# Attention block: score matmuls contract over all 128 partitions, with zero-padded query tiles per head half

A Trainium2 kernel in raw Bass, reviewed for correctness before it was run.

## The reference

~~~python
import numpy as np
import jax
import jax.numpy as jnp
def _softmax(x, axis=-1):
    return jax.nn.softmax(x, axis=axis)
def _gelu(x):
    return jax.nn.gelu(x, approximate=True)
def _silu(x):
    return jax.nn.silu(x)
def _sigmoid(x):
    return jax.nn.sigmoid(x)
def _layernorm(x, axis=-1, eps=1e-05):
    m = jnp.mean(x, axis=axis, keepdims=True)
    v = jnp.var(x, axis=axis, keepdims=True)
    return (x - m) / jnp.sqrt(v + eps)
def _scatter_add(tgt, idx, src, axis=0):
    return tgt.at[idx].add(src)
def _segment_sum(src, seg, n):
    return jax.ops.segment_sum(src, seg, n)
kernel_name = 'mk_prb_d1_jaxref_r8_773d7e'
def setup_inputs(seed: int=0):
    np.random.seed(seed)
    _w = jnp.asarray
    def _L0_attn_setup():
        import jax, jax.numpy as jnp
        import numpy as np
        import math
        N_HEADS = 16
        DIM = 128
        B, S = (2, 256)
        def _split_heads(x, n_heads):
            b, s, d = x.shape
            dh = d // n_heads
            return x.reshape(b, s, n_heads, dh).transpose(0, 2, 1, 3)
        key = jax.random.key(seed)
        ks = jax.random.split(key, 9)
        std = 0.02
        inp = {'query': jax.random.normal(ks[0], (B, S, DIM), dtype=jnp.float32), 'mask': jnp.ones((B, S), dtype=jnp.int64), 'q_w': jax.random.normal(ks[1], (DIM, DIM), dtype=jnp.float32) * std, 'q_b': jnp.zeros((DIM,), dtype=jnp.float32), 'k_w': jax.random.normal(ks[2], (DIM, DIM), dtype=jnp.float32) * std, 'k_b': jnp.zeros((DIM,), dtype=jnp.float32), 'v_w': jax.random.normal(ks[3], (DIM, DIM), dtype=jnp.float32) * std, 'v_b': jnp.zeros((DIM,), dtype=jnp.float32), 'out_w': jax.random.normal(ks[4], (DIM, DIM), dtype=jnp.float32) * std, 'out_b': jnp.zeros((DIM,), dtype=jnp.float32)}
        return inp
    _L0_attn_in = _L0_attn_setup()
    def _L0_ffn_setup():
        import jax, jax.numpy as jnp
        import numpy as np
        B, S, D_MODEL, D_FF, E, R, TOP_K = (4, 256, 128, 512, 8, 16, 2)
        key = jax.random.key(seed)
        ks = jax.random.split(key, 9)
        sd = 1.0 / np.sqrt(D_MODEL)
        return {'hidden_states': jax.random.normal(ks[0], (B, S, D_MODEL), jnp.float32), 'wi': jax.random.normal(ks[1], (D_FF, D_MODEL), jnp.float32) * sd, 'bi': jax.random.normal(ks[2], (D_FF,), jnp.float32) * 0.01, 'wo': jax.random.normal(ks[3], (D_MODEL, D_FF), jnp.float32) * (1.0 / np.sqrt(D_FF)), 'bo': jax.random.normal(ks[4], (D_MODEL,), jnp.float32) * 0.01, 'lora_A': jax.random.normal(ks[5], (E, R, D_MODEL), jnp.float32) * sd, 'lora_B': jax.random.normal(ks[6], (E, D_FF, R), jnp.float32) * 0.02, 'gate_w': jax.random.normal(ks[7], (E, D_MODEL), jnp.float32) * sd, 'gate_b': jax.random.normal(ks[8], (E,), jnp.float32) * 0.01}
    _L0_ffn_in = _L0_ffn_setup()
    _d = {'L0_attn_query': _L0_attn_in['query'], 'L0_attn_mask': _L0_attn_in['mask'], 'L0_attn_q_w': _L0_attn_in['q_w'], 'L0_attn_q_b': _L0_attn_in['q_b'], 'L0_attn_k_w': _L0_attn_in['k_w'], 'L0_attn_k_b': _L0_attn_in['k_b'], 'L0_attn_v_w': _L0_attn_in['v_w'], 'L0_attn_v_b': _L0_attn_in['v_b'], 'L0_attn_out_w': _L0_attn_in['out_w'], 'L0_attn_out_b': _L0_attn_in['out_b'], 'L0_ffn_wi': _L0_ffn_in['wi'], 'L0_ffn_bi': _L0_ffn_in['bi'], 'L0_ffn_wo': _L0_ffn_in['wo'], 'L0_ffn_bo': _L0_ffn_in['bo'], 'L0_ffn_lora_A': _L0_ffn_in['lora_A'], 'L0_ffn_lora_B': _L0_ffn_in['lora_B'], 'L0_ffn_gate_w': _L0_ffn_in['gate_w'], 'L0_ffn_gate_b': _L0_ffn_in['gate_b']}
    _x0 = _d['L0_attn_query']
    _d['L0_attn_query'] = jax.random.normal(jax.random.fold_in(jax.random.key(seed), 1), (2, 2048, 128), dtype=_x0.dtype)
    del _x0
    return _d
def reference(L0_attn_query, L0_attn_mask, L0_attn_q_w, L0_attn_q_b, L0_attn_k_w, L0_attn_k_b, L0_attn_v_w, L0_attn_v_b, L0_attn_out_w, L0_attn_out_b, L0_ffn_wi, L0_ffn_bi, L0_ffn_wo, L0_ffn_bo, L0_ffn_lora_A, L0_ffn_lora_B, L0_ffn_gate_w, L0_ffn_gate_b):
    def _L0_attn_ref(query, mask, q_w, q_b, k_w, k_b, v_w, v_b, out_w, out_b):
        import jax, jax.numpy as jnp
        import numpy as np
        import math
        N_HEADS = 16
        DIM = 128
        B, S = (2, 256)
        def _split_heads(x, n_heads):
            b, s, d = x.shape
            dh = d // n_heads
            return x.reshape(b, s, n_heads, dh).transpose(0, 2, 1, 3)
        b, s, d = query.shape
        h = N_HEADS
        dh = d // h
        scale = math.sqrt(dh)
        q = _split_heads(query @ q_w.T + q_b, h) / scale
        k = _split_heads(query @ k_w.T + k_b, h)
        v = _split_heads(query @ v_w.T + v_b, h)
        scores = jnp.einsum('bhqd,bhkd->bhqk', q, k)
        attn = jax.nn.softmax(scores.astype(jnp.float32), axis=-1).astype(query.dtype)
        ctx = jnp.einsum('bhqk,bhkd->bhqd', attn, v)
        ctx = ctx.transpose(0, 2, 1, 3).reshape(b, s, d)
        out = ctx @ out_w.T + out_b
        return out
    def _L0_ffn_ref(hidden_states, wi, bi, wo, bo, lora_A, lora_B, gate_w, gate_b):
        import jax, jax.numpy as jnp
        import numpy as np
        B, S, D_MODEL, D_FF, E, R, TOP_K = (4, 256, 128, 512, 8, 16, 2)
        logits = jnp.einsum('bsd,ed->bse', hidden_states, gate_w) + gate_b
        scores = jax.nn.softmax(logits, axis=-1)
        top_v, top_i = jax.lax.top_k(scores, TOP_K)
        val_sum = top_v.sum(axis=-1)
        out = jnp.zeros_like(hidden_states)
        for e in range(E):
            count = (top_i == e).sum(axis=-1).astype(hidden_states.dtype)
            gate = count * val_sum
            inter = jnp.einsum('bsd,fd->bsf', hidden_states, wi) + bi + jnp.einsum('bsr,fr->bsf', jnp.einsum('bsd,rd->bsr', hidden_states, lora_A[e]), lora_B[e])
            h = jax.nn.relu(inter)
            expert_out = jnp.einsum('bsf,df->bsd', h, wo) + bo
            out = out + gate[..., None] * expert_out
        return out
    x = L0_attn_query
    xn = _layernorm(x, axis=-1)
    x = x + _L0_attn_ref(xn, L0_attn_mask, L0_attn_q_w, L0_attn_q_b, L0_attn_k_w, L0_attn_k_b, L0_attn_v_w, L0_attn_v_b, L0_attn_out_w, L0_attn_out_b) + _L0_ffn_ref(xn, L0_ffn_wi, L0_ffn_bi, L0_ffn_wo, L0_ffn_bo, L0_ffn_lora_A, L0_ffn_lora_B, L0_ffn_gate_w, L0_ffn_gate_b)
    return x
_drawn_inputs = setup_inputs
def setup_inputs(seed=0):
    import zlib
    import numpy as np
    out = dict(_drawn_inputs(seed))
    spreads = {'L0_attn_q_b': (0.0, 0.8),
     'L0_attn_k_b': (0.0, 0.8),
     'L0_attn_v_b': (0.0, 0.466),
     'L0_attn_out_b': (0.0, 0.1)}
    factors = {'L0_attn_q_w': 8.0,
     'L0_attn_k_w': 8.0,
     'L0_attn_v_w': 8.0,
     'L0_attn_out_w': 3.511,
     'L0_ffn_bi': 8.0,
     'L0_ffn_bo': 6.355,
     'L0_ffn_gate_b': 8.0}
    for name, (base, spread) in spreads.items():
        noise = np.random.default_rng([zlib.crc32(name.encode()), seed]).standard_normal(out[name].shape)
        drawn = base * np.exp(spread * noise) if base else spread * noise
        out[name] = jnp.asarray(drawn.astype(out[name].dtype))
    for name, factor in factors.items():
        out[name] = (out[name] * factor).astype(out[name].dtype)
    return out
~~~

## The kernel before

This version passed the check below.

~~~python
from contextlib import ExitStack
import concourse.bass as bass
from concourse import mybir
F32 = mybir.dt.float32
BF16 = mybir.dt.bfloat16
ALU = mybir.AluOpType
ACT = mybir.ActivationFunctionType
AX = mybir.AxisListType
P = 128
D = 128
H = 16
DH = D // H
B = 2
S = 2048
T = B * S
E, R = 8, 16
F = 512
FC = F // P
G = 512
GT = G // P
NG = T // G
EPS = 1e-5
SCALE = float(DH) ** -0.5
NPART = 3
Q_PART = (0, 0, 0, 1, 1, 2)
K_PART = (0, 1, 2, 0, 1, 0)
NSLOT = len(Q_PART)
DOTS = NSLOT * DH
ROWS = DOTS + NPART
HG = 4
NHG = H // HG
QC = S // G
NCH = B * NHG * QC
KT = S // P
KC = S // G
TILES = KT * HG
MAXOPS = 2 * KT
LEAD = 5
VW = DH + 1
W3 = D + E + E * R
LINKS = 19
class Chain:
    def __init__(self, engine, sem):
        self.engine, self.sem, self.base, self.n = engine, sem, 0, 0
    def link(self, ins):
        self.n += 1
        ins.then_inc(self.sem, 1)
        self.engine.wait_ge(self.sem, self.base + self.n)
def tokens_block(nc, io, keep):
    with ExitStack() as ctx:
        sb = lambda name, shape, dt=F32: ctx.enter_context(nc.sbuf_tensor(name, shape, dt))
        ps = lambda name, shape: ctx.enter_context(nc.psum_tensor(name, shape, F32))
        sem = lambda name: ctx.enter_context(nc.semaphore(name))
        x, ident, v_aug, y_tok = keep["x"], keep["ident"], keep["v_aug"], keep["y_tok"]
        wq, wk = sb("wq", [P, D]), sb("wk", [P, D])
        w3 = sb("w3", [P, W3])
        wi, lora_b, wo = sb("wi", [P, F]), sb("lora_b", [P, F]), sb("wo", [P, FC, D])
        qb, kb, qbs, bi = sb("qb", [P, 1]), sb("kb", [P, 1]), sb("qbs", [P, 1]), sb("bi", [P, FC])
        vb_row, gb_row, bo_row, ob_row = sb("vb_row", [P, D]), sb("gb_row", [P, E]), sb("bo_row", [P, D]), sb("ob_row", [P, D])
        bo2_row, rank_w = sb("bo2_row", [P, D]), sb("rank_w", [P, E])
        stats, mv, rstd = sb("stats", [P, GT, 6]), sb("mv", [P, GT, 2]), sb("rstd", [P, GT])
        var_eps, eps, minus_half = sb("var_eps", [P, GT]), sb("eps", [P, GT]), sb("minus_half", [P, GT])
        xn = sb("xn", [P, GT, D])
        xnT = [sb(f"xnT{i}", [P, G]) for i in range(2)]
        qk32, rest = sb("qk32", [P, 2, G]), sb("rest", [P, 2, G])
        parts = sb("parts", [P, 2, NPART, G], BF16)
        raw = sb("raw", [P, GT, W3])
        lg, ex, sc, sc2, eq = (sb(n, [P, GT, E]) for n in ("lg", "ex", "sc", "sc2", "eq"))
        mask = [sb(f"mask{s}", [P, GT, E]) for s in range(2)]
        mx, sm, m1, m2, wmax = (sb(n, [P, GT]) for n in ("mx", "sm", "m1", "m2", "wmax"))
        vs = [sb(f"vs{i}", [P, GT]) for i in range(2)]
        am = [sb(f"am{s}", [P, GT, E * R]) for s in range(2)]
        amT = [[sb(f"amT{i}{s}", [P, G]) for s in range(2)] for i in range(2)]
        xob = [sb(f"xob{i}", [P, GT, D]) for i in range(2)]
        hs = [[sb(f"hs{f}{s}", [P, G]) for s in range(2)] for f in range(2)]
        hT = sb("hT", [P, FC, G])
        y1, y2 = sb("y1", [P, GT, D]), sb("y2", [P, GT, D])
        psA = ps("psA", [P, G])
        psQK = ps("psQK", [P, 2, G])
        psV = ps("psV", [P, 2, G])
        psZ = ps("psZ", [P, 2, G])
        psY = ps("psY", [P, GT, D])
        x_first, x_rest, w_loaded, consts = sem("x_first"), sem("x_rest"), sem("w_loaded"), sem("consts")
        stats_ready, rstd_ready, xn_ready = sem("stats_ready"), sem("rstd_ready"), sem("xn_ready")
        xnT_turned, xnT_ready, qk_ps = sem("xnT_turned"), sem("xnT_ready"), sem("qk_ps")
        qk32_ready, hi_ready, rest_ready, mid_ready, parts_ready = (
            sem("qk32_ready"), sem("hi_ready"), sem("rest_ready"), sem("mid_ready"), sem("parts_ready"))
        parts_stored = sem("parts_stored")
        vga_ps, raw_copied, lg_ready, ex_ready, masks_ready = (
            sem("vga_ps"), sem("raw_copied"), sem("lg_ready"), sem("ex_ready"), sem("masks_ready"))
        v_kept, xob_ready, am_ready, amT_turned, amT_ready = (
            sem("v_kept"), sem("xob_ready"), sem("am_ready"), sem("amT_turned"), sem("amT_ready"))
        z_ready, z_read, z_used, h_added, y_ps, y_read, y_done = (
            sem("z_ready"), sem("z_read"), sem("z_used"), sem("h_added"), sem("y_ps"), sem("y_read"), sem("y_done"))
        dve_link, pool_link = sem("dve_link"), sem("pool_link")
        passed = sem("passed")
        NW = 15
        NCONST = 7 + E
        def schedule(project, experts, masked):
            def step(g, par, first=False, last=False):
                project(g, par, first, last)
                if not first:
                    experts(g - 1, 1 - par)
                masked(g, par, first, last)
            return step
        def run(engine, step, experts, before_loop=None, per_pair=0, chain=None):
            step(0, 0, first=True)
            base = chain.n if chain else 0
            with engine.Fori(0, (NG - 2) // 2) as i:
                if chain:
                    chain.base, chain.n = i * per_pair + base, 0
                step(2 * i + 1, 1)
                step(2 * i + 2, 0)
            if chain:
                assert chain.n == per_pair, chain.n
                chain.base, chain.n = base + per_pair * ((NG - 2) // 2), 0
            step(NG - 1, 1, last=True)
            experts(NG - 1, 1)
        block = ctx.enter_context(nc.Block())
        @block.sync
        def _(sp):
            sp.dma_start(x[:, 0:GT, :], io["x"][:, 0:GT, :]).then_inc(x_first, 16)
            for dst, src in ((wq, io["q_wT"]), (wk, io["k_wT"]), (w3[:, 0:D], io["v_wT"]), (w3[:, D:D + E], io["gate_wT"]),
                             (w3[:, D + E:W3], io["lora_AT"]), (qb, io["q_b"]), (kb, io["k_b"])):
                sp.dma_start(dst if isinstance(dst, bass.AP) else dst[:], src).then_inc(w_loaded, 16)
            sp.dma_start(vb_row[:], io["v_b"].partition_broadcast(P)).then_inc(w_loaded, 16)
            sp.dma_start(gb_row[:], io["gate_b"].partition_broadcast(P)).then_inc(w_loaded, 16)
            sp.dma_start(bo_row[:], io["bo"].partition_broadcast(P)).then_inc(w_loaded, 16)
            sp.dma_start(ob_row[:], io["out_b"].partition_broadcast(P)).then_inc(w_loaded, 16)
            sp.dma_start(x[:, GT:, :], io["x"][:, GT:, :]).then_inc(x_rest, 16)
            sp.dma_start(wi[:], io["wiT"]).then_inc(w_loaded, 16)
            sp.dma_start(bi[:], io["bi"]).then_inc(w_loaded, 16)
            sp.dma_start(lora_b[:], io["lora_BT"]).then_inc(w_loaded, 16)
            sp.dma_start(wo[:], io["woT"]).then_inc(w_loaded, 16)
            with sp.Fori(0, NG) as g:
                sp.wait_ge(parts_ready, g + 1)
                sp.sem_inc(passed, 1)
                for qk in range(2):
                    dst = io["scratch"][qk, :, bass.ds(g // QC, 1), :, bass.ds(g % QC * G, G)]
                    sp.dma_start(dst.rearrange("s b c t -> c (b s) t"), parts[:, qk, :, :]).then_inc(parts_stored, 16)
            sp.wait_ge(parts_stored, 32 * NG)
        @block.gpsimd
        def _(pool):
            pool.memset(ident[:], 0.0).then_inc(consts, 1)
            pool.wait_ge(consts, 1)
            pool.affine_select(out=ident[:], in_=ident[:], compare_op=ALU.not_equal, fill=1.0, base=0,
                               pattern=[[-1, P]], channel_multiplier=1).then_inc(consts, 1)
            pool.memset(v_aug[:, :, :, DH:VW], 1.0).then_inc(consts, 1)
            pool.memset(minus_half[:], -0.5).then_inc(consts, 1)
            pool.memset(eps[:], EPS).then_inc(consts, 1)
            for e in range(E):
                pool.memset(rank_w[:, e:e + 1], float(E - e)).then_inc(consts, 1)
            pool.wait_ge(w_loaded, 16 * NW)
            pool.tensor_scalar(bo2_row[:], bo_row[:], 2.0, None, ALU.mult).then_inc(consts, 1)
            pool.tensor_scalar(qbs[:], qb[:], SCALE, None, ALU.mult).then_inc(consts, 1)
            def norm(g):
                pool.wait_ge(stats_ready, g + 1)
                pool.tensor_tensor(var_eps[:], mv[:, :, 1], eps[:], ALU.add).then_inc(pool_link, 1)
                pool.wait_ge(pool_link, g + 1)
                pool.tensor_tensor(rstd[:], var_eps[:], minus_half[:], ALU.pow).then_inc(rstd_ready, 1)
            def project(g, par, first, last):
                if first:
                    pool.wait_ge(x_first, 16)
                else:
                    pool.wait_ge(x_rest, 16)
                    pool.wait_ge(y_done, g)
                xg = x[:, bass.ds(g * GT, GT), :]
                pool.tensor_tensor(xob[par][:], xg, ob_row[:].unsqueeze(1).broadcast_to([P, GT, D]),
                                   ALU.add).then_inc(xob_ready, 1)
                if not last:
                    norm(g + 1)
                pool.wait_ge(raw_copied, 4 * g + 4)
                vdst = v_aug[:, bass.ds(g // QC * NHG, NHG), bass.ds(g % QC * GT * HG, GT * HG), 0:DH]
                for j in range(GT):
                    pool.tensor_tensor(vdst[:, :, j * HG:(j + 1) * HG, :],
                                       raw[:, j, 0:D].rearrange("p (u h d) -> p u h d", u=NHG, d=DH),
                                       vb_row[:].rearrange("p (u h d) -> p u h d", u=NHG, d=DH),
                                       ALU.add).then_inc(v_kept, 1)
            def experts(g, par):
                pass
            def masked(g, par, first, last):
                pool.wait_ge(masks_ready, g + 1)
                if not first:
                    pool.wait_ge(amT_turned, g)
                for s in range(2):
                    pool.tensor_tensor(am[s][:].rearrange("p j (e r) -> p j e r", r=R),
                                       raw[:, :, D + E:W3].rearrange("p j (e r) -> p j e r", r=R),
                                       mask[s][:].unsqueeze(3).broadcast_to([P, GT, E, R]), ALU.mult).then_inc(am_ready, 1)
            pool.wait_ge(consts, NCONST)
            norm(0)
            run(pool, schedule(project, experts, masked), experts)
        @block.vector
        def _(dve):
            chain = Chain(dve, dve_link)
            link = chain.link
            bc = lambda a, n=E: a.unsqueeze(2).broadcast_to([P, GT, n])
            def norm(g, first=False):
                if first:
                    dve.wait_ge(x_first, 16)
                else:
                    dve.wait_ge(x_rest, 16)
                    dve.wait_ge(xnT_turned, g)
                for j in range(GT):
                    ins = dve.bn_stats(stats[:, j, :], x[:, bass.ds(g * GT + j, 1), :].rearrange("p a d -> p (a d)"))
                link(ins)
                dve.sem_inc(passed, 1)
                for j in range(GT):
                    ins = dve.bn_aggr(mv[:, j, :], stats[:, j, :])
                ins.then_inc(stats_ready, 1)
                dve.wait_ge(rstd_ready, g + 1)
                for j in range(GT):
                    ins = dve.tensor_scalar(xn[:, j, :], x[:, bass.ds(g * GT + j, 1), :].rearrange("p a d -> p (a d)"),
                                            mv[:, j, 0:1], rstd[:, j:j + 1], ALU.subtract, ALU.mult)
                ins.then_inc(xn_ready, 1)
            def project(g, par, first, last):
                dve.wait_ge(hi_ready, g + 1)
                dve.tensor_tensor(rest[:], qk32[:], parts[:, :, 0, :], ALU.subtract).then_inc(rest_ready, 1)
                dve.wait_ge(mid_ready, g + 1)
                dve.tensor_tensor(parts[:, :, 2, :], rest[:], parts[:, :, 1, :], ALU.subtract).then_inc(parts_ready, 1)
                dve.wait_ge(raw_copied, 4 * g + 4)
                if first:
                    dve.wait_ge(consts, NCONST)
                link(dve.tensor_tensor(lg[:], raw[:, :, D:D + E], gb_row[:].unsqueeze(1).broadcast_to([P, GT, E]), ALU.add))
                link(dve.tensor_reduce(mx[:], lg[:], AX.X, ALU.max))
                dve.tensor_tensor(lg[:], lg[:], bc(mx[:]), ALU.subtract).then_inc(lg_ready, 1)
                dve.wait_ge(ex_ready, g + 1)
                link(dve.tensor_reduce(sm[:], ex[:], AX.X, ALU.add))
                link(dve.reciprocal(sm[:], sm[:]))
                link(dve.tensor_tensor(sc[:], ex[:], bc(sm[:]), ALU.mult))
                ranks = rank_w[:].unsqueeze(1).broadcast_to([P, GT, E])
                src, best = sc, m1
                for s in range(2):
                    link(dve.tensor_reduce(best[:], src[:], AX.X, ALU.max))
                    link(dve.tensor_tensor(eq[:], src[:], bc(best[:]), ALU.is_equal))
                    link(dve.tensor_tensor(eq[:], eq[:], ranks, ALU.mult))
                    link(dve.tensor_reduce(wmax[:], eq[:], AX.X, ALU.max))
                    if s == 0:
                        if not first:
                            dve.wait_ge(am_ready, 2 * g)
                        link(dve.tensor_tensor(mask[0][:], eq[:], bc(wmax[:]), ALU.is_equal))
                        link(dve.scalar_tensor_tensor(out=sc2[:], in0=mask[0][:], scalar=-2.0, in1=sc[:],
                                                      op0=ALU.mult, op1=ALU.add))
                        src, best = sc2, m2
                link(dve.tensor_tensor(vs[par][:], m1[:], m2[:], ALU.add))
                dve.tensor_tensor(mask[1][:], eq[:], bc(wmax[:]), ALU.is_equal).then_inc(masks_ready, 1)
            def experts(g, par):
                for f in range(FC):
                    dve.wait_ge(z_read, 8 * g + 2 * f + 4)
                    if f == 0:
                        dve.wait_ge(y_ps, g + 1)
                    dve.tensor_tensor(hT[:, f, :], hs[f % 2][0][:], hs[f % 2][1][:], ALU.add).then_inc(h_added, 1)
                dve.wait_ge(y_ps, g + 2)
                link(dve.tensor_tensor(y1[:], psY[:], bo2_row[:].unsqueeze(1).broadcast_to([P, GT, D]), ALU.add))
                dve.sem_inc(y_read, 1)
                link(dve.tensor_tensor(y2[:], y1[:], vs[par][:].unsqueeze(2).broadcast_to([P, GT, D]), ALU.mult))
                dve.wait_ge(xob_ready, g + 1)
                dve.tensor_tensor(y_tok[:, bass.ds(g * GT, GT), :], y2[:], xob[par][:], ALU.add).then_inc(y_done, 1)
            def masked(g, par, first, last):
                if not last:
                    norm(g + 1)
            dve.sem_inc(h_added, 2)
            dve.sem_inc(y_read, 1)
            dve.sem_inc(y_done, 1)
            norm(0, first=True)
            run(dve, schedule(project, experts, masked), experts, per_pair=2 * LINKS, chain=chain)
        @block.scalar
        def _(act):
            def project(g, par, first, last):
                act.wait_ge(xnT_turned, g + 1)
                if first:
                    act.wait_ge(consts, NCONST)
                    act.wait_ge(w_loaded, 16 * NW)
                else:
                    act.wait_ge(z_used, g)
                act.copy(xnT[par][:], psA[:]).then_inc(xnT_ready, 1)
                act.wait_ge(qk_ps, g + 1)
                if not first:
                    act.wait_ge(parts_ready, g)
                act.activation(qk32[:, 0, :], psQK[:, 0, :], ACT.Identity, bias=qbs[:, 0:1], scale=SCALE)
                act.activation(qk32[:, 1, :], psQK[:, 1, :], ACT.Identity, bias=kb[:, 0:1]).then_inc(qk32_ready, 1)
                act.wait_ge(qk32_ready, g + 1)
                if not first:
                    act.wait_ge(parts_stored, 32 * g)
                act.copy(parts[:, :, 0, :], qk32[:]).then_inc(hi_ready, 1)
                if not first:
                    act.wait_ge(v_kept, 4 * g)
                    act.wait_ge(lg_ready, g)
                for j in range(GT):
                    act.wait_ge(vga_ps, 4 * g + j + 1)
                    if j == 0 and not first:
                        act.wait_ge(am_ready, 2 * g)
                    act.copy(raw[:, j, :], psV[:, j % 2, 0:W3]).then_inc(raw_copied, 1)
                    if j == 1:
                        act.wait_ge(rest_ready, g + 1)
                        act.copy(parts[:, :, 1, :], rest[:]).then_inc(mid_ready, 1)
                act.wait_ge(lg_ready, g + 1)
                act.activation(ex[:], lg[:], ACT.Exp).then_inc(ex_ready, 1)
            def experts(g, par):
                for f in range(FC):
                    act.wait_ge(h_added, 4 * g + f + 1)
                    for s in range(2):
                        act.wait_ge(z_ready, 8 * g + 2 * f + s + 1)
                        act.activation(hs[f % 2][s][:], psZ[:, s, :], ACT.Relu, bias=bi[:, f:f + 1]).then_inc(z_read, 1)
            def masked(g, par, first, last):
                for s in range(2):
                    act.wait_ge(amT_turned, g + 1)
                    ins = act.copy(amT[par][s][:], psV[:, s, :])
                ins.then_inc(amT_ready, 1)
            act.sem_inc(z_read, 2)
            run(act, schedule(project, experts, masked), experts)
        @block.tensor
        def _(pe):
            def project(g, par, first, last):
                pe.wait_ge(xn_ready, g + 1)
                if first:
                    pe.wait_ge(consts, NCONST)
                    pe.wait_ge(w_loaded, 16 * NW)
                else:
                    pe.wait_ge(xnT_ready, g)
                for j in range(GT):
                    mm = pe.transpose(psA[:, j * P:(j + 1) * P], xn[:, j, :], ident[:])
                mm.then_inc(xnT_turned, 1)
                pe.wait_ge(xnT_ready, g + 1)
                if not first:
                    pe.wait_ge(hi_ready, g)
                pe.matmul(psQK[:, 0, :], wq[:], xnT[par][:], start=True, stop=True)
                pe.matmul(psQK[:, 1, :], wk[:], xnT[par][:], start=True, stop=True).then_inc(qk_ps, 1)
                for j in range(GT):
                    if j < 2:
                        if not first:
                            pe.wait_ge(amT_ready, g)
                    else:
                        pe.wait_ge(raw_copied, 4 * g + j - 1)
                    pe.matmul(psV[:, j % 2, 0:W3], xnT[par][:, j * P:(j + 1) * P], w3[:],
                              start=True, stop=True).then_inc(vga_ps, 1)
            def experts(g, par):
                pe.wait_ge(amT_ready, g + 1)
                for f in range(FC):
                    for s in range(2):
                        pe.wait_ge(z_read, 8 * g + 2 * f + s + 1)
                        fs = slice(f * P, (f + 1) * P)
                        pe.matmul(psZ[:, s, :], wi[:, fs], xnT[par][:], start=True, stop=False)
                        pe.matmul(psZ[:, s, :], lora_b[:, fs], amT[par][s][:], start=False, stop=True).then_inc(z_ready, 1)
                pe.wait_ge(z_ready, 8 * g + 8)
                pe.sem_inc(z_used, 1)
                pe.wait_ge(h_added, 4 * g + 4 + 2)
                pe.wait_ge(y_read, g + 1)
                for j in range(GT):
                    for f in range(FC):
                        mm = pe.matmul(psY[:, j, :], hT[:, f, j * P:(j + 1) * P], wo[:, f, :],
                                       start=(f == 0), stop=(f == FC - 1))
                mm.then_inc(y_ps, 1)
            def masked(g, par, first, last):
                pe.wait_ge(am_ready, 2 * g + 2)
                pe.wait_ge(raw_copied, 4 * g + 4)
                for s in range(2):
                    for j in range(GT):
                        mm = pe.transpose(psV[:, s, j * P:(j + 1) * P], am[s][:, j, :], ident[:])
                mm.then_inc(amT_turned, 1)
            pe.sem_inc(z_used, 1)
            pe.sem_inc(y_ps, 1)
            run(pe, schedule(project, experts, masked), experts)
def attention_block(nc, io, keep):
    with ExitStack() as ctx:
        sb = lambda name, shape, dt=F32: ctx.enter_context(nc.sbuf_tensor(name, shape, dt))
        ps = lambda name, shape: ctx.enter_context(nc.psum_tensor(name, shape, F32))
        sem = lambda name: ctx.enter_context(nc.semaphore(name))
        ident, v_aug, ctx_tok = keep["ident"], keep["v_aug"], keep["ctx_tok"]
        kM, kE = ([sb(f"{n}{i}", [P, 2, S], BF16) for i in range(2)] for n in ("kM", "kE"))
        qM, qE = ([sb(f"{n}{i}", [P, 2, G], BF16) for i in range(2)] for n in ("qM", "qE"))
        v = [sb(f"v{i}", [P, TILES * VW]) for i in range(2)]
        probs = sb("probs", [P, 2, HG, G])
        pmax = sb("pmax", [P, 2, 2, GT, KC])
        negmax = sb("negmax", [P, P])
        m_rest = sb("m_rest", [4 * GT, 2, P])
        m_parts = sb("m_parts", [4 * GT, NPART, P], BF16)
        acc_sb = sb("acc_sb", [P, G])
        rden = sb("rden", [P, GT * HG])
        psE = ps("psE", [P, 2, G])
        psM = ps("psM", [P, 2, 2, G])
        psO = ps("psO", [P, G])
        psT = ps("psT", [P, GT, P])
        ones_set = sem("ones_set")
        m_loaded = [sem("m_loaded0"), sem("m_loaded1")]
        e_loaded, rows_loaded = sem("e_loaded"), sem("rows_loaded")
        scores_ready, exp_done, pv_done = sem("scores_ready"), sem("exp_done"), sem("pv_done")
        m_ready, m_done = sem("m_ready"), sem("m_done")
        negmax_ready, negmax_turned, rows_ready, rows_step = (
            sem("negmax_ready"), sem("negmax_turned"), sem("rows_ready"), sem("rows_step"))
        acc_saved, ctx_turned, rden_ready, ctx_done = sem("acc_saved"), sem("ctx_turned"), sem("rden_ready"), sem("ctx_done")
        neg_set, passed = sem("neg_set"), sem("passed")
        NLOAD = 2 * 2 * NSLOT
        NCOPY = 5
        TURN = KT - LEAD + 2
        def chunk_steps(c, par, step, maxima=2, exp_chunk=True, last=False):
            for p in range(1, KT + 1):
                cc, kt, cpar = (c, p, par) if p < KT else (c + 1, 0, 1 - par)
                m = p - 1 + LEAD
                mx = (c + 1, m, 1 - par) if m < KT else (c + 2, m - KT, par)
                if maxima < (1 if m < KT else 2):
                    mx = None
                with_scores = (exp_chunk or p == KT) and not (last and p == KT)
                step(c, par, cc, kt, cpar, with_scores, mx, exp_chunk, p == TURN and maxima >= 1, maxima)
        def all_chunks(engine, step):
            for g in range(LEAD):
                step(-1, 1, -1, -1, 1, False, (0, g, 0), False, False, 2)
            chunk_steps(-1, 1, step, exp_chunk=False)
            with engine.Fori(0, (NCH - 2) // 2) as i:
                chunk_steps(2 * i, 0, step)
                chunk_steps(2 * i + 1, 1, step)
            chunk_steps(NCH - 2, 0, step, maxima=1)
            chunk_steps(NCH - 1, 1, step, maxima=0, last=True)
        block = ctx.enter_context(nc.Block())
        @block.sync
        def _(sp):
            def load_m(c, par):
                unit, qc = c // QC, c % QC
                for sc, dst, which, cols in ((io["scratch"][0], qM, Q_PART, G), (io["scratch"][1], kM, K_PART, S)):
                    for slot in range(NSLOT):
                        src = sc[which[slot]].rearrange("b (u j k d) t -> (b u) k d j t", u=NHG, j=2, k=2)
                        for jj in range(2):
                            part = src[bass.ds(unit, 1), jj, :, :, bass.ds(qc * G, G) if cols == G else slice(0, S)]
                            r = 64 * jj + DH * slot
                            sp.dma_start(dst[par][r:r + DH, :, :], part.rearrange("a d j t -> (a d) j t")).then_inc(m_loaded[par], 16)
            def copy_e(c, par):
                for jj in range(2):
                    rows = slice(64 * jj, 64 * jj + DOTS)
                    sp.dma_start(kE[par][rows, :, :], kM[par][rows, :, :]).then_inc(e_loaded, 16)
                    sp.dma_start(qE[par][rows, :, :], qM[par][rows, :, :]).then_inc(e_loaded, 16)
                sp.dma_start(v[par][:], v_aug[:, bass.ds(c // QC, 1), :, :].rearrange("p u n w -> p (u n w)")).then_inc(e_loaded, 16)
            def load_rows(par):
                for jj in range(2):
                    for n in range(NPART):
                        r = 64 * jj + DOTS + n
                        sp.dma_start(qE[par][r:r + 1, :, :].rearrange("p j (t q) -> p (j t) q", q=P),
                                     m_parts[2 * GT * jj:2 * GT * (jj + 1), n, :]).then_inc(rows_loaded, 16)
            def chunk(c, par, load=True):
                sp.wait_ge(scores_ready, TILES * c + 1)
                sp.sem_inc(passed, 1)
                sp.wait_ge(pv_done, KT * c + 2)
                sp.sem_inc(passed, 1)
                copy_e(c + 1, 1 - par)
                sp.wait_ge(rows_ready, c + 2)
                load_rows(1 - par)
                if load:
                    sp.wait_ge(e_loaded, 16 * NCOPY * (c + 2))
                    sp.sem_inc(passed, 1)
                    sp.wait_ge(m_ready, MAXOPS * (c + 2))
                    sp.sem_inc(passed, 1)
                    load_m((c + 3) % NCH, 1 - par)
            sp.wait_ge(ones_set, 2)
            load_m(0, 0)
            load_m(1, 1)
            sp.wait_ge(m_loaded[0], 16 * NLOAD)
            copy_e(0, 0)
            sp.wait_ge(rows_ready, 1)
            load_rows(0)
            sp.wait_ge(e_loaded, 16 * NCOPY)
            sp.wait_ge(m_ready, MAXOPS)
            load_m(2, 0)
            with sp.Fori(0, (NCH - 2) // 2) as i:
                chunk(2 * i, 0)
                chunk(2 * i + 1, 1)
            chunk(NCH - 2, 0, load=False)
            sp.wait_ge(m_loaded[0], 16 * NLOAD * (NCH // 2 + 1))
        @block.gpsimd
        def _(pool):
            for t in kM + kE:
                ins = pool.memset(t[:], 1.0)
            ins.then_inc(ones_set, 1)
            pool.wait_ge(ones_set, 1)
            for t in qM + qE:
                ins = pool.memset(t[:], 0.0)
            ins.then_inc(ones_set, 1)
        @block.tensor
        def _(pe):
            def max_scores(mc, mg, mpar, h):
                op = MAXOPS * mc + 2 * mg + h
                n = 2 * mg + h
                j2, qt, kc = n // (GT * KC), n // KC % GT, n % KC
                if n == 0:
                    pe.wait_ge(m_loaded[mpar], (mc // 2 + 1) * (16 * NLOAD))
                pe.wait_ge(m_done, op + 1)
                for jj in range(2):
                    rows = slice(64 * jj, 64 * jj + DOTS)
                    mm = pe.matmul(psM[:, h, jj, :], qM[mpar][rows, j2, qt * P:(qt + 1) * P],
                                   kM[mpar][rows, j2, kc * G:(kc + 1) * G], start=True, stop=True)
                mm.then_inc(m_ready, 1)
            def scores(cc, kt, cpar, j2):
                if kt == 0 and j2 == 0:
                    pe.wait_ge(e_loaded, (cc + 1) * (16 * NCOPY))
                    pe.wait_ge(rows_loaded, (cc + 1) * (16 * 2 * NPART))
                for jj in range(2):
                    n = TILES * cc + HG * kt + 2 * j2 + jj
                    rows = slice(64 * jj, 64 * jj + ROWS)
                    pe.wait_ge(exp_done, n + 1)
                    pe.matmul(psE[:, jj, :], kE[cpar][rows, j2, kt * P:(kt + 1) * P], qE[cpar][rows, j2, :],
                              start=True, stop=True).then_inc(scores_ready, 1)
            def products(c, kt, par):
                if kt == 0:
                    pe.wait_ge(acc_saved, c + 1)
                pe.wait_ge(exp_done, TILES * c + HG * (kt + 1) + 2)
                for g in range(HG):
                    mm = pe.matmul(psO[32 * g:32 * g + VW, :], v[par][:, (HG * kt + g) * VW:(HG * kt + g + 1) * VW],
                                   probs[:, kt % 2, g, :], start=(kt == 0), stop=(kt == KT - 1))
                mm.then_inc(pv_done, 1)
            def step(c, par, cc, kt, cpar, with_scores, mx, exp_chunk, turn, maxima):
                for h in range(2):
                    if with_scores:
                        scores(cc, kt, cpar, h)
                    if mx:
                        max_scores(*mx, h)
                    if h == 0 and exp_chunk:
                        products(c, (kt - 1) % KT, par)
                if turn:
                    pe.wait_ge(negmax_ready, c + 2)
                    if exp_chunk:
                        pe.wait_ge(ctx_done, c + 1)
                    pe.transpose(psT[:, 0, :], negmax[:], ident[:]).then_inc(negmax_turned, 1)
                if exp_chunk and kt == 0:
                    pe.wait_ge(acc_saved, c + 2)
                    if maxima >= 1:
                        pe.wait_ge(rows_ready, c + 2)
                    else:
                        pe.wait_ge(ctx_done, c + 1)
                    for j in range(GT):
                        tr = pe.transpose(psT[:, j, :], acc_sb[:, j * P:(j + 1) * P], ident[:])
                    tr.then_inc(ctx_turned, 1)
            pe.sem_inc(pv_done, 2)
            pe.sem_inc(ctx_turned, 1)
            all_chunks(pe, step)
        @block.scalar
        def _(act):
            def step(c, par, cc, kt, cpar, with_scores, mx, exp_chunk, turn, maxima):
                for j2 in range(2):
                    if with_scores:
                        if j2 == 0:
                            act.wait_ge(pv_done, KT * cc + kt + 1)
                        for jj in range(2):
                            n = TILES * cc + HG * kt + 2 * j2 + jj
                            act.wait_ge(scores_ready, n + 1)
                            act.activation(probs[:, kt % 2, 2 * j2 + jj, :], psE[:, jj, :], ACT.Exp).then_inc(exp_done, 1)
                    if j2 == 0 and kt == 0 and exp_chunk:
                        act.wait_ge(pv_done, KT * (c + 1) + 2)
                        act.wait_ge(ctx_turned, c + 1)
                        act.copy(acc_sb[:], psO[:]).then_inc(acc_saved, 1)
            act.sem_inc(exp_done, 2)
            all_chunks(act, step)
        @block.vector
        def _(dve):
            def step(c, par, cc, kt, cpar, with_scores, mx, exp_chunk, turn, maxima):
                for h in range(2):
                    if not mx:
                        break
                    mc, mg, mpar = mx
                    n = 2 * mg + h
                    j2, qt, kc = n // (GT * KC), n // KC % GT, n % KC
                    dve.wait_ge(m_ready, MAXOPS * mc + n + 1)
                    if n == 0 and (exp_chunk or mc == 1):
                        dve.wait_ge(negmax_ready, mc)
                    dve.tensor_reduce(pmax[:, :, j2, qt, kc], psM[:, h, :, :], AX.X, ALU.max).then_inc(m_done, 1)
                if mx and mx[1] == KT - 1:
                    mc = mx[0]
                    dve.wait_ge(m_done, MAXOPS * (mc + 1) + 2)
                    if exp_chunk:
                        dve.wait_ge(negmax_turned, mc)
                    dve.tensor_reduce(negmax[:, 0:4 * GT].rearrange("p (a b) -> p a b", b=GT),
                                      pmax[:].rearrange("p i j t k -> p (i j) t k"), AX.X, ALU.max,
                                      negate=True).then_inc(negmax_ready, 1)
                if turn:
                    m, rows = c + 1, slice(0, 4 * GT)
                    dve.wait_ge(negmax_turned, m + 1)
                    if exp_chunk:
                        dve.wait_ge(rows_loaded, m * (16 * 2 * NPART))
                    dve.tensor_copy(m_parts[:, 0, :], psT[rows, 0, :]).then_inc(rows_step, 1)
                    dve.wait_ge(rows_step, 3 * m + 1)
                    dve.tensor_tensor(m_rest[:, 0, :], psT[rows, 0, :], m_parts[:, 0, :], ALU.subtract).then_inc(rows_step, 1)
                    dve.wait_ge(rows_step, 3 * m + 2)
                    dve.tensor_copy(m_parts[:, 1, :], m_rest[:, 0, :]).then_inc(rows_step, 1)
                    dve.wait_ge(rows_step, 3 * m + 3)
                    dve.tensor_tensor(m_parts[:, 2, :], m_rest[:, 0, :], m_parts[:, 1, :], ALU.subtract).then_inc(rows_ready, 1)
                if exp_chunk and kt == 0:
                    turned = psT[:].rearrange("p j (g w) -> p (j g) w", g=HG)
                    dve.wait_ge(ctx_turned, c + 2)
                    dve.reciprocal(rden[:].unsqueeze(2), turned[:, :, DH:VW]).then_inc(rden_ready, 1)
                    dve.wait_ge(rden_ready, c + 1)
                    dst = ctx_tok[:, bass.ds(c // QC, 1), bass.ds(c % QC * GT, GT), :]
                    dve.tensor_tensor(dst.rearrange("p u j (g d) -> p (u j) g d", g=HG),
                                      psT[:].rearrange("p j (g w) -> p j g w", g=HG)[:, :, :, 0:DH],
                                      rden[:].rearrange("p (j g) -> p j g", g=HG).unsqueeze(3).broadcast_to([P, GT, HG, DH]),
                                      ALU.mult).then_inc(ctx_done, 1)
            dve.memset(psO[:], 0.0).then_inc(acc_saved, 1)
            dve.memset(negmax[:], 0.0).then_inc(neg_set, 1)
            dve.wait_ge(neg_set, 1)
            dve.sem_inc(m_done, 2)
            dve.sem_inc(ctx_done, 1)
            all_chunks(dve, step)
def output_block(nc, io, keep):
    with ExitStack() as ctx:
        sb = lambda name, shape: ctx.enter_context(nc.sbuf_tensor(name, shape, F32))
        ps = lambda name, shape: ctx.enter_context(nc.psum_tensor(name, shape, F32))
        sem = lambda name: ctx.enter_context(nc.semaphore(name))
        ident, ctx_tok, y_tok = keep["ident"], keep["ctx_tok"], keep["y_tok"]
        out_w = sb("out_w", [P, D])
        ctx_g = [sb(f"ctx_g{i}", [P, GT, D]) for i in range(2)]
        ctxT = [sb(f"ctxT{i}", [P, G]) for i in range(2)]
        res = sb("res", [P, T // P, D])
        psC, psW = ps("psC", [P, 2, G]), ps("psW", [P, 2, GT, D])
        w_loaded, gathered, turned, copied, projected, added, stored = (
            sem(n) for n in ("w_loaded", "gathered", "turned", "copied", "projected", "added", "stored"))
        block = ctx.enter_context(nc.Block())
        @block.sync
        def _(sp):
            sp.dma_start(out_w[:], io["out_wT"]).then_inc(w_loaded, 16)
            for g in range(NG):
                sp.wait_ge(added, g + 1)
                sp.dma_start(io["out"][:, g * GT:(g + 1) * GT, :], res[:, g * GT:(g + 1) * GT, :]).then_inc(stored, 16)
            sp.wait_ge(stored, 16 * NG)
        @block.gpsimd
        def _(pool):
            for g in range(NG):
                if g >= 2:
                    pool.wait_ge(turned, g - 1)
                b, qc = g // QC, g % QC
                src = ctx_tok[:, b * NHG:(b + 1) * NHG, qc * GT:(qc + 1) * GT, :].rearrange("p u j e -> p j u e")
                pool.tensor_copy(ctx_g[g % 2][:].rearrange("p j (u e) -> p j u e", u=NHG), src).then_inc(gathered, 1)
        @block.tensor
        def _(pe):
            def project(g):
                pe.wait_ge(copied, g + 1)
                if g >= 2:
                    pe.wait_ge(added, g - 1)
                for j in range(GT):
                    mm = pe.matmul(psW[:, g % 2, j, :], ctxT[g % 2][:, j * P:(j + 1) * P], out_w[:], start=True, stop=True)
                mm.then_inc(projected, 1)
            pe.wait_ge(w_loaded, 16)
            for g in range(NG):
                pe.wait_ge(gathered, g + 1)
                if g >= 2:
                    pe.wait_ge(copied, g - 1)
                for j in range(GT):
                    tr = pe.transpose(psC[:, g % 2, j * P:(j + 1) * P], ctx_g[g % 2][:, j, :], ident[:])
                tr.then_inc(turned, 1)
                if g >= 1:
                    project(g - 1)
            project(NG - 1)
        @block.scalar
        def _(act):
            for g in range(NG):
                act.wait_ge(turned, g + 1)
                if g >= 2:
                    act.wait_ge(projected, g - 1)
                act.copy(ctxT[g % 2][:], psC[:, g % 2, :]).then_inc(copied, 1)
        @block.vector
        def _(dve):
            for g in range(NG):
                dve.wait_ge(projected, g + 1)
                dve.tensor_tensor(res[:, g * GT:(g + 1) * GT, :], psW[:, g % 2, :, :],
                                  y_tok[:, g * GT:(g + 1) * GT, :], ALU.add).then_inc(added, 1)
def build(nc, io):
    with ExitStack() as ctx:
        sb = lambda name, shape: ctx.enter_context(nc.sbuf_tensor(name, shape, F32))
        keep = {
            "ident": sb("ident", [P, P]),
            "y_tok": sb("y_tok", [P, T // P, D]),
            "ctx_tok": sb("ctx_tok", [P, B * NHG, QC * GT, HG * DH]),
        }
        with ExitStack() as inner:
            isb = lambda name, shape: inner.enter_context(nc.sbuf_tensor(name, shape, F32))
            keep["v_aug"] = isb("v_aug", [P, B * NHG, TILES, VW])
            with nc.sbuf_tensor("x", [P, T // P, D], F32) as x:
                keep["x"] = x
                tokens_block(nc, io, keep)
            attention_block(nc, io, keep)
        output_block(nc, io, keep)
def kernel(L0_attn_query, L0_attn_mask, L0_attn_q_w, L0_attn_q_b, L0_attn_k_w, L0_attn_k_b, L0_attn_v_w, L0_attn_v_b,
           L0_attn_out_w, L0_attn_out_b, L0_ffn_wi, L0_ffn_bi, L0_ffn_wo, L0_ffn_bo, L0_ffn_lora_A, L0_ffn_lora_B,
           L0_ffn_gate_w, L0_ffn_gate_b):
    import numpy as np
    import concourse.bacc as bacc
    from concourse.bass_utils import run_bass_kernel_spmd
    c = np.ascontiguousarray
    lay = {
        "x": c(np.asarray(L0_attn_query)),
        "q_wT": c(np.asarray(L0_attn_q_w).T), "k_wT": c(np.asarray(L0_attn_k_w).T),
        "v_wT": c(np.asarray(L0_attn_v_w).T), "out_wT": c(np.asarray(L0_attn_out_w).T),
        "q_b": c(L0_attn_q_b), "k_b": c(L0_attn_k_b), "v_b": c(L0_attn_v_b), "out_b": c(L0_attn_out_b),
        "gate_wT": c(np.asarray(L0_ffn_gate_w).T), "gate_b": c(L0_ffn_gate_b),
        "wiT": c(np.asarray(L0_ffn_wi).T), "bi": c(np.asarray(L0_ffn_bi).reshape(FC, P).T), "woT": c(np.asarray(L0_ffn_wo).T), "bo": c(L0_ffn_bo),
        "lora_AT": c(np.asarray(L0_ffn_lora_A).reshape(E * R, D).T),
        "lora_BT": c(np.asarray(L0_ffn_lora_B).transpose(0, 2, 1).reshape(E * R, F)),
    }
    nc = bacc.Bacc("TRN2", target_bir_lowering=False, num_devices=1)
    io = {n: nc.dram_tensor(f"in_{n}", a.shape, F32, kind="ExternalInput").ap() for n, a in lay.items()}
    out = nc.dram_tensor("out", (B, S, D), F32, kind="ExternalOutput").ap()
    io["x"] = io["x"].rearrange("b (n p) d -> p (b n) d", p=P)
    io["out"] = out.rearrange("b (n p) d -> p (b n) d", p=P)
    io["woT"] = io["woT"].rearrange("(f p) d -> p f d", p=P)
    io["q_b"] = io["q_b"].unsqueeze(1)
    io["k_b"] = io["k_b"].unsqueeze(1)
    io["scratch"] = nc.dram_tensor("qk_parts", (2, NPART, B, D, S), BF16, kind="Internal").ap()
    build(nc, io)
    r = run_bass_kernel_spmd(nc, [{f"in_{n}": a for n, a in lay.items()}], core_ids=[0])
    return r.results[0]["out"]
~~~

## The change

Each score matmul used to contract over a 48- or 51-row slice that starts at partition 0 or 64, one slice per head half `jj`. The change gives `qM` and `qE` an extra `jj` axis, so each half has its own 128-partition query tile that is zero outside its own rows. The matmuls then take all 128 partitions of `kM`/`kE` and of the query tile, and the zeros cancel the other half's keys and the filler rows. The loads, the copies and the max-row inserts address the `jj` plane that belongs to their rows.

~~~diff
--- before.py
+++ after.py
@@ -25,9 +25,8 @@
 Q_PART = (0, 0, 0, 1, 1, 2)
 K_PART = (0, 1, 2, 0, 1, 0)
 NSLOT = len(Q_PART)
 DOTS = NSLOT * DH
-ROWS = DOTS + NPART
 HG = 4
 NHG = H // HG
 QC = S // G
 NCH = B * NHG * QC
@@ -366,9 +365,9 @@
         ps = lambda name, shape: ctx.enter_context(nc.psum_tensor(name, shape, F32))
         sem = lambda name: ctx.enter_context(nc.semaphore(name))
         ident, v_aug, ctx_tok = keep["ident"], keep["v_aug"], keep["ctx_tok"]
         kM, kE = ([sb(f"{n}{i}", [P, 2, S], BF16) for i in range(2)] for n in ("kM", "kE"))
-        qM, qE = ([sb(f"{n}{i}", [P, 2, G], BF16) for i in range(2)] for n in ("qM", "qE"))
+        qM, qE = ([sb(f"{n}{i}", [P, 2, 2, G], BF16) for i in range(2)] for n in ("qM", "qE"))
         v = [sb(f"v{i}", [P, TILES * VW]) for i in range(2)]
         probs = sb("probs", [P, 2, HG, G])
         pmax = sb("pmax", [P, 2, 2, GT, KC])
         negmax = sb("negmax", [P, P])
@@ -420,20 +419,20 @@
                         src = sc[which[slot]].rearrange("b (u j k d) t -> (b u) k d j t", u=NHG, j=2, k=2)
                         for jj in range(2):
                             part = src[bass.ds(unit, 1), jj, :, :, bass.ds(qc * G, G) if cols == G else slice(0, S)]
                             r = 64 * jj + DH * slot
-                            sp.dma_start(dst[par][r:r + DH, :, :], part.rearrange("a d j t -> (a d) j t")).then_inc(m_loaded[par], 16)
+                            sp.dma_start(dst[par][r:r + DH, jj, :, :] if cols == G else dst[par][r:r + DH, :, :], part.rearrange("a d j t -> (a d) j t")).then_inc(m_loaded[par], 16)
             def copy_e(c, par):
                 for jj in range(2):
                     rows = slice(64 * jj, 64 * jj + DOTS)
                     sp.dma_start(kE[par][rows, :, :], kM[par][rows, :, :]).then_inc(e_loaded, 16)
-                    sp.dma_start(qE[par][rows, :, :], qM[par][rows, :, :]).then_inc(e_loaded, 16)
+                    sp.dma_start(qE[par][rows, jj, :, :], qM[par][rows, jj, :, :]).then_inc(e_loaded, 16)
                 sp.dma_start(v[par][:], v_aug[:, bass.ds(c // QC, 1), :, :].rearrange("p u n w -> p (u n w)")).then_inc(e_loaded, 16)
             def load_rows(par):
                 for jj in range(2):
                     for n in range(NPART):
                         r = 64 * jj + DOTS + n
-                        sp.dma_start(qE[par][r:r + 1, :, :].rearrange("p j (t q) -> p (j t) q", q=P),
+                        sp.dma_start(qE[par][r:r + 1, jj, :, :].rearrange("p j (t q) -> p (j t) q", q=P),
                                      m_parts[2 * GT * jj:2 * GT * (jj + 1), n, :]).then_inc(rows_loaded, 16)
             def chunk(c, par, load=True):
                 sp.wait_ge(scores_ready, TILES * c + 1)
                 sp.sem_inc(passed, 1)
@@ -481,21 +480,19 @@
                 if n == 0:
                     pe.wait_ge(m_loaded[mpar], (mc // 2 + 1) * (16 * NLOAD))
                 pe.wait_ge(m_done, op + 1)
                 for jj in range(2):
-                    rows = slice(64 * jj, 64 * jj + DOTS)
-                    mm = pe.matmul(psM[:, h, jj, :], qM[mpar][rows, j2, qt * P:(qt + 1) * P],
-                                   kM[mpar][rows, j2, kc * G:(kc + 1) * G], start=True, stop=True)
+                    mm = pe.matmul(psM[:, h, jj, :], qM[mpar][:, jj, j2, qt * P:(qt + 1) * P],
+                                   kM[mpar][:, j2, kc * G:(kc + 1) * G], start=True, stop=True)
                 mm.then_inc(m_ready, 1)
             def scores(cc, kt, cpar, j2):
                 if kt == 0 and j2 == 0:
                     pe.wait_ge(e_loaded, (cc + 1) * (16 * NCOPY))
                     pe.wait_ge(rows_loaded, (cc + 1) * (16 * 2 * NPART))
                 for jj in range(2):
                     n = TILES * cc + HG * kt + 2 * j2 + jj
-                    rows = slice(64 * jj, 64 * jj + ROWS)
                     pe.wait_ge(exp_done, n + 1)
-                    pe.matmul(psE[:, jj, :], kE[cpar][rows, j2, kt * P:(kt + 1) * P], qE[cpar][rows, j2, :],
+                    pe.matmul(psE[:, jj, :], kE[cpar][:, j2, kt * P:(kt + 1) * P], qE[cpar][:, jj, j2, :],
                               start=True, stop=True).then_inc(scores_ready, 1)
             def products(c, kt, par):
                 if kt == 0:
                     pe.wait_ge(acc_saved, c + 1)
~~~

## The check

The check is the build for the chip, then a run in the instruction-level simulator with its race detector on. The run must end, and the outputs must be finite and agree with the reference within bounds. The ways it can end:

A. it passes
B. a data race: two accesses to the same memory (SBUF, PSUM or DRAM) that nothing orders, a PSUM bank conflict among them
C. a semaphore race: a wait that different increments can meet, or an increment or clear that is not ordered with a wait and can change what the wait sees
D. deadlock or hang: instructions wait on each other for ever, whether the build finds the cycle, the simulator stops, or the run times out
E. NaN or inf turns up in an output or on the way
F. wrong values: finite, but they differ from the reference by more than the check allows
G. a read of memory that was never written or still holds another tile's data, or an access out of bounds
H. the build refuses the kernel: no space, an operand or instruction that the hardware rules do not allow, or a check of the builder such as low-precision accumulation
I. the chip stops the program with an error

## The review, before the run

**Zero padding (most at stake).** The sum now runs over partitions that nobody reads in the old code, so every one must be finite, and the query side must be zero there.
- `for t in qM + qE: ins = pool.memset(t[:], 0.0)` covers the whole new `[P, 2, 2, G]` tile, both `jj` planes.
- Later writes to `qM` go only to `dst[par][r:r + DH, jj, :, :]` with `r = 64 * jj + DH * slot`. That is rows 0..47 of plane 0 and rows 64..111 of plane 1.
- `copy_e` writes the same rows and plane of `qE`. `load_rows` writes rows 48..50 of plane 0 and 112..114 of plane 1.
- No write reaches rows 64..127 of plane 0 or rows 0..63 of plane 1, so they stay zero for all 32 chunks.

**Key side.** `kM` and `kE` are set to 1.0 everywhere, then rows 0..47 and 64..111 are loaded.
- For `jj=0` in the exp pass, rows 0..47 give the dot product and rows 48..50 give 1.0 times the three parts of minus the maximum. Rows 51..63 give 1.0 times 0, and rows 64..127 give finite keys, or ones, times 0.
- `jj=1` mirrors this. In the max pass the filler rows have `qM` = 0.
- The values match the old 48- and 51-row sums, so numerics do not move.

**Order of the memsets against the new PE reads.** PE now reads memset-only bytes of `qM`, `kM` and `qE`. The chain is the pool increment, `sp.wait_ge(ones_set, 2)`, the DMA, then `m_loaded` or `e_loaded` awaited by PE. Only the last memset of each group carries an increment. The old version already relied on that for the `kE0` rows 48..50, which PE read and only a memset wrote.

**Reads now cross halves.** A `jj=0` matmul reads rows that the `jj=1` DMAs write, so each wait must cover both halves.
- `m_loaded` waits for `16 * NLOAD` per load, with NLOAD = 2·2·6 = 24. `load_m` issues 2 tensors × 6 slots × 2 halves = 24 DMAs.
- `e_loaded` waits for 16·5 per chunk, and `copy_e` issues 2·2+1 = 5.
- `rows_loaded` waits for 16·2·3 per chunk, and `load_rows` issues 6. Every wait covers both halves.

**Reuse.**
- `copy_e(c + 1, 1 - par)` follows `scores_ready >= TILES*c + 1`. Every score matmul increments, so all of chunk c-1, the last reader of that `kE`/`qE` parity, has finished.
- `load_m((c + 3) % NCH, 1 - par)` follows `m_ready >= MAXOPS*(c + 2)`, so the max matmuls of chunk c+1 are done. It also follows `e_loaded` for the copy out of `qM`. The `m_ready` increment sits on the second matmul of the pair, and PE finishes in order.
- The last wrapped load runs at c=29 into parity 0. It makes 17 loads there, matching `NCH // 2 + 1`.

**PSUM.** The banks are unchanged: psM 4, psE 2, psO 1, psT 1, total 8. The `m_done` and `exp_done` guards are untouched, and each matmul still fills one bank with its own start flag.

**Shapes.**
- `qM[mpar][:, jj, j2, qt*P:(qt+1)*P]` is [128,128] against a `kM` slice of [128,512].
- The DMA destination slice is [8,2,512], as is `part`. The conditional expression ends before the comma, so it is one argument.
- `qE[par][r:r + 1, jj, :, :]` is [1,2,512], and its rearrange to [1,8,128] still merges, because the `j` stride of 512 is four times 128.
- `ROWS` was used only in `scores`, and no `rows` name is left dangling in the two PE helpers.

**Space.** Each query tile grows from 2 to 4 KiB per partition, adding 8 KiB over four tiles. The attention block with the kept tensors comes to about 124 KiB per partition, well under the roughly 208 KiB that the Trainium skill's SBUF page calls usable.

**Deadlock.** No wait, increment or loop bound changed.

**Least trusted place.** The zero planes of `qM`/`qE` rest on one early group of memsets with a single increment. The transitive order through SP and the DMAs covers them.

A 0.94, B 0.02, C 0.005, D 0.005, E 0.005, F 0.01, G 0.005, H 0.01, I 0.00

Forecast: A

## The result

The version passed the check.

## Which parts matter

Each of these was run through the same check:

- the change without its part at lines 424 to 424 (from `sp.dma_start(dst[par][r:r + DH, :, :], part.rearrange("a d j t -> (a d`) of the kernel before: was refused by the build ("AssertionError: in_.size() = 8192, out.size() = 16384 in_.shape = (8, 2, 512), out.shape = (8, 2, 2, 512) /   line 671, in build: attention_block(nc, io, keep) /   line 413, in attention_block: @block.sync")
- the change without its part at lines 429 to 429 (from `sp.dma_start(qE[par][rows, :, :], qM[par][rows, :, :]).then_inc(e_load`) of the kernel before: passed the check

## Why

**Zero planes.** The change trades a row slice for a multiplication by zero, so the padding decides the values. `for t in qM + qE:` with `ins = pool.memset(t[:], 0.0)` clears both `jj` planes of all four tiles. After that, plane 0 of `qM` is written only in rows 0..47 and plane 1 only in rows 64..111, since `r = 64 * jj + DH * slot` and the destination is `dst[par][r:r + DH, jj, :, :]`. `load_rows` adds rows 48..50 of `qE` plane 0 and rows 112..114 of plane 1. Rows 64..127 of plane 0 and rows 0..63 of plane 1 are never given a nonzero value. Had `load_rows` used one plane for both halves, one half's maximum would have entered the other half's exponents (not run).

**Finite keys.** Zero cancels only a finite factor. The simulator fills unwritten memory with NaN, and the new sums read rows 51..63 and 115..127 of `kE`, and rows 48..63 and 112..127 of `kM`, which no DMA fills. `for t in kM + kE:` with `pool.memset(t[:], 1.0)` covers the whole tiles. A memset limited to the maximum rows would have left the other filler rows unwritten by this block, and nothing would then make their products with zero vanish (not run).

**Order of the memsets.** Pool increments `ones_set` after the last tile of each group, SP waits with `sp.wait_ge(ones_set, 2)` before its first DMA, and PE waits for those DMAs through `m_loaded`, `e_loaded` and `rows_loaded`. PE's reads of bytes that only a memset wrote are therefore ordered through SP.

**Both halves in one wait.** Each matmul now reads rows loaded for both halves. The waits count whole loads: 24 DMAs in `load_m` against `NLOAD`, five in `copy_e` against `NCOPY`, six in `load_rows` against `2 * NPART`. A wait on a separate semaphore for one half's loads would have been enough for that half's old matmul and too little for this one (not run).

**Reuse.** `sp.wait_ge(scores_ready, TILES * c + 1)` comes before `copy_e(c + 1, 1 - par)`. All score matmuls of chunk c-1, the last readers of that parity of `kE` and `qE`, are then complete; the `pv_done` wait does the same for `v`. `sp.wait_ge(m_ready, MAXOPS * (c + 2))` and `sp.wait_ge(e_loaded, 16 * NCOPY * (c + 2))` come before the next `load_m` into `1 - par`. They cover the maximum matmuls of chunk c+1 and the copy out of `qM`.

**What the partial runs decide.** Without the new index in `load_m`, the build refused the kernel: the source is `(8, 2, 512)` and the destination `(8, 2, 2, 512)`. That slip cannot reach the simulator.

Without the new index in `copy_e`, the kernel passed. `qE[par][rows, :, :]` and `qM[par][rows, :, :]` then both have the shape [48, 2, 2, 512]. For `jj=0` the copy also moves rows 0..47 of plane 1, which are zero in `qM`, onto rows that are zero in `qE`; `jj=1` mirrors this. Neither copy touches the maximum rows. The index therefore halves the query bytes copied and is not needed for the values.

**Not settled.** No run left out the zeroing, the `load_rows` index or the matmul operands. No run compares the new scores bit for bit with the old ones, and no time is shown.

## On a chip

No chip run is shown, and the pass says nothing of speed. The Trainium skill's page "TensorE: Matmul & The Clock Gate" says matmuls in different row groups can run concurrently; the two halves used to sit at partitions 0 and 64 and now each take all 128, so any such overlap is gone, and its cost is not measured here.

## The review in hindsight

The forecast of A was right. The deciding step was to list every later write to `qM` and `qE` by row and plane, and to conclude that "they stay zero for all 32 chunks". With it went the check that the filler rows of `kM` and `kE` are finite ones. The count of whole loads against each wait closed the new reads across halves.

One support rested on precedent. For memsets without their own increment, the review said "The old version already relied on that". The Trainium skill's "GPSIMD Engine Reference" supports it: each core begins the next instruction only after its own share of the last one, and an instruction completes when all eight cores are done. From that it can be inferred, though the page does not say it outright, that completion of the last memset covers the earlier ones.

The review described the plane that `copy_e` addresses without asking whether that index matters. Its own finding, that the other plane is zero in those rows, already implied that copying both planes gives the same values, as the partial run showed.

"numerics do not move" is an argument about added zeros. The check shows agreement within bounds, not equal bits.

## What to carry to other kernels

When a matmul is widened from a slice to all partitions with zero padding, list every write to the padded operand by row and plane, and check that the other operand is finite on every row that is now read. Recount each wait, since one matmul now depends on loads that used to serve another. When a tile gains an axis, a DMA whose source keeps the old shape no longer matches in element count, which the build refused here, but one whose two sides both gain the axis can build, as here, and moves more data, so look at what the extra plane holds.
